# A change to a kernel

A Trainium2 kernel in raw Bass for eight cores. Each change is traced through the code before it is run; then its result is given, and at the end why.

## The inputs

From the reference program:

~~~python
kernel_name = 'mk_seq_preln_d1_jaxref_1024_bda8b1'
def setup_inputs(seed: int = 0):
    np.random.seed(seed)
    _w = jnp.asarray
    def _L0_attn_setup():
        import jax, jax.numpy as jnp
        import numpy as np
        N_HEADS = 1
        LATENT_DIM = 1024
        SCALE = 1.0 / float(np.sqrt(LATENT_DIM * N_HEADS))
        key = jax.random.key(seed)
        kx, kq, ko = jax.random.split(key, 3)
        B, S, D = (4, 4096, 1024)
        x = jax.random.normal(kx, (B, S, D), dtype=jnp.float32)
        w_qkv = jax.random.normal(kq, (3 * N_HEADS * (LATENT_DIM // N_HEADS), D), dtype=jnp.float32) * 0.02
        w_o = jax.random.normal(ko, (LATENT_DIM, N_HEADS * (LATENT_DIM // N_HEADS)), dtype=jnp.float32) * 0.02
        return {'x': x, 'w_qkv': w_qkv, 'w_o': w_o}
    _L0_attn_in = _L0_attn_setup()
    def _L0_ffn_setup():
        import jax, jax.numpy as jnp
        import numpy as np
        EPS = 1e-06
        LN_EPS = 1e-05
        def _absmean_core(W):
            gamma = jnp.mean(jnp.abs(W)) + EPS
            Ws = W / gamma
            Wq = jnp.sign(Ws) * jnp.minimum(jnp.round(jnp.abs(Ws)), 1.0)
            return (Wq, gamma)
        @jax.custom_vjp
        def absmean(W):
            return _absmean_core(W)[0]
        def _absmean_fwd(W):
            Wq, gamma = _absmean_core(W)
            return (Wq, gamma)
        def _absmean_bwd(gamma, g):
            return (g / gamma,)
        absmean.defvjp(_absmean_fwd, _absmean_bwd)
        def layernorm(x, w, b, eps=LN_EPS):
            mu = jnp.mean(x, axis=-1, keepdims=True)
            var = jnp.mean((x - mu) ** 2, axis=-1, keepdims=True)
            return (x - mu) * jax.lax.rsqrt(var + eps) * w + b
        key = jax.random.key(seed)
        k1, k2, k3 = jax.random.split(key, 3)
        d, h = (1024, 4096)
        B, T = (8, 2048)
        return {'x': jax.random.normal(k1, (B, T, d), jnp.float32), 'W_fc': jax.random.normal(k2, (h, d), jnp.float32), 'ln_w': jnp.ones((h,), jnp.float32), 'ln_b': jnp.zeros((h,), jnp.float32), 'W_proj': jax.random.normal(k3, (d, h), jnp.float32)}
    _L0_ffn_in = _L0_ffn_setup()
    _d = {
        "L0_attn_x": _L0_attn_in["x"],
        "L0_attn_w_qkv": _L0_attn_in["w_qkv"],
        "L0_attn_w_o": _L0_attn_in["w_o"],
        "L0_ffn_W_fc": _L0_ffn_in["W_fc"],
        "L0_ffn_ln_w": _L0_ffn_in["ln_w"],
        "L0_ffn_ln_b": _L0_ffn_in["ln_b"],
        "L0_ffn_W_proj": _L0_ffn_in["W_proj"],
    }
    _x0 = _d["L0_attn_x"]
    _d["L0_attn_x"] = jax.random.normal(jax.random.fold_in(jax.random.key(seed), 1), (16, 2048, 1024), dtype=_x0.dtype)
    del _x0
    return _d
~~~

## The kernel

This version passes the check below. Parts that the changes do not touch are left out, as marked.

~~~python
import numpy as np
import concourse.bass as bass
import concourse.mybir as mybir
from concourse.bass_utils import run_bass_kernel_spmd
from contextlib import ExitStack
F32 = mybir.dt.float32
I32 = mybir.dt.int32
I8 = mybir.dt.int8
BF16 = mybir.dt.bfloat16
F16 = mybir.dt.float16
F8 = mybir.dt.float8e4
AX = mybir.AxisListType.X
# ... lines 13 to 16 left out
D = 1024
H = 4096
NB = 8
NJ = 32
# ... lines 21 to 28 left out
N_QP0 = NJ - J_QP
NF = 3
LS = lambda b: 1024.0 if b <= NF else 256.0
# ... lines 32 to 35 left out
def build_nc():
# ... lines 37 to 53 left out
    ps = lambda n, w: es.enter_context(nc.psum_tensor(n, [128, w], F32))
    sem = lambda n: es.enter_context(nc.semaphore(n))
    top = [(nc.sbuf_base + 31) // 32 * 32]
    def at(n, shape, dt, offset):
        return nc.alloc_sbuf_tensor_at(n, shape, dt, offset=offset)
    def new(n, shape, dt, nbytes):
        o = top[0]
        top[0] += (nbytes + 31) // 32 * 32
        return at(n, shape, dt, o)
    with es:
        big = top[0]
        top[0] += 131072
        WF = at("WF", [128, NJ, D], F32, big)
        WO1 = at("WO1", [128, 4, D], F32, big + 114688)
        G = at("G", [128, NJ, 2, 512], F16, big)
        QP = at("QP", [128, NJ, D], F8, big + 65536)
        hi32 = big + 98304
        GG = at("GG", [128, 4 + NJ, 2, 256], F16, big)
        QS = at("QS", [128, 3, 16, 512], F8, big + 36864)
        U = at("U", [128, D], F32, hi32)
        AV = [at(f"AV{k}", [128, D], F32, hi32 + 4096 * (1 + k)) for k in range(2)]
        ATT1 = at("ATT1", [128, D], F32, hi32 + 12288)
        XE = [at(f"XE{k}", [128, D], F32, hi32 + 16384 + 4096 * k) for k in range(2)]
        TR = [at(f"TR{k}", [128, D], F32, hi32 + 24576 + 4096 * k) for k in range(2)]
        wv_at = top[0]
        QF = new("QF", [128, NJ, D], F8, 32768)
        WV = at("WV", [128, 8, D], F32, wv_at)
        lt_at = top[0]
        LT = new("LT", [128, 2, 8, 512], F16, 16384)
        WO0 = at("WO0", [128, 4, D], F32, lt_at)
        XRT = new("XR", [128, 4, D], F32, 16384)
        XR = [XRT[:, k, :] for k in range(4)]
        XR2 = [XRT[:, 2 * k:2 * k + 2, :].rearrange("p k d -> p (k d)") for k in range(2)]
        XS = [at(f"XS{n}", [128, D], F32, wv_at + 4096 * n) for n in range(8)]
        XS += [at(f"XS{8 + n}", [128, D], F32, lt_at + 4096 * n) for n in range(4)] + XR
        att0_at = top[0]
        ATT0 = new("ATT0", [128, D], F32, 4096)
        LTW = [at(f"LTW{k}", [128, 2, 4, 256], F16, o) for k, o in enumerate(
            [lt_at, lt_at + 4096, lt_at + 8192, lt_at + 12288, att0_at, hi32 + 20480, hi32 + 28672])]
        QUAD = XRT[:].rearrange("p k d -> p (k d)").rearrange("p (x c r) -> p x c r", c=8, r=32)
        B11, B12 = QUAD[:, 0:8, 0:4, :], QUAD[:, 8:16, 0:4, :]
        B21, B22 = QUAD[:, 0:8, 4:8, :], QUAD[:, 8:16, 4:8, :]
        T1 = TR[0][:].rearrange("p (x c r) -> p x c r", x=8, c=4)
        FACTOR = [B11, B21, B22, T1, B12, B11, B21]
        s_at = top[0]
        S1 = new("S1", [128, 512], F32, 2048)
        S2 = new("S2", [128, 512], F32, 2048)
# ... lines 101 to 107 stand in the diff
        ident16 = at("ident16", [128, 128], F16, i16_at)
        HL0 = [at("HLa", [128, 2, D], F16, gt_at), at("HLb", [128, 2, D], F16, s_at)]
        HL = lambda gr: HL0[gr % 2]
        ATT = [ATT0, ATT1]
        lnw = new("lnw_c", [128, 32], F32, 128)
        lnb = new("lnb_c", [128, 32], F32, 128)
        LW = new("LW", [128, NJ, 6], BF16, 384)
        ident = new("ident_c", [128, 128], F32, 512)
        small = new("small", [128, 188], F32, 752)
        _c = [0]
        def cols(n):
            a = _c[0]
            _c[0] += n
            return small[:, a:a + n]
        E32 = cols(32); one = cols(1); selu = cols(1); selv = cols(1)
        mx = cols(1); icc = cols(1); cc = cols(1)
# ... lines 124 to 126 left out
        vcol = cols(8); acol = cols(8); kcol = cols(1)
# ... lines 128 to 130 left out
        FB = ps("FB", 2048)
        PB = ps("PB", 2048)
        F = [FB[:, 512 * k:512 * k + 512] for k in range(4)]
        P = [PB[:, 1024 * k:1024 * k + 1024] for k in range(2)]
        GSQ = lambda c: P[1][:, 512 * (c % 2):512 * (c % 2) + 512] if c < NJ else GTQ[:, 2, :]
        fcb = lambda b: FB if b % 2 == 1 else PB
        oth = lambda b: PB if b % 2 == 1 else FB
        def pbank(b, tg):
            if b < NF:
                return P[tg % 2]
            half = 1024 * (tg % 2)
            return (oth if tg < 2 else fcb)(b)[:, half:half + 1024]
# ... lines 143 to 155 left out
        v_rc1 = sem("v_rc1"); v_v = sem("v_v"); v_a = sem("v_a"); v_wa = sem("v_wa"); v_att = sem("v_att")
# ... lines 157 to 159 left out
        v_hi = sem("v_hi"); v_rs = sem("v_rs"); v_s2 = sem("v_s2"); v_g = sem("v_g"); v_ev = sem("v_ev"); v_i16 = sem("v_i16")
        v_uv = sem("v_uv"); v_uvs = sem("v_uvs")
        v_rc3 = sem("v_rc3"); v_pf = sem("v_pf"); v_rest = sem("v_rest")
# ... lines 163 to 168 left out
        p_tr = sem("p_tr"); p_mx = sem("p_mx"); p_sv = sem("p_sv"); p_vb = sem("p_vb"); p_ab = sem("p_ab")
# ... lines 170 to 172 left out
        for b in range(1, NB):
# ... lines 174 to 189 left out
            return LTW[k][:, s, :, :].rearrange("p c (x r) -> p x c r", x=8)
        def landed(r):
            return d_ring[r % 4], 16 * (r // 4 + 1)
        def released(m):
            what, n = ring[m]
            if what == "ln2":
                return v_lo, n + 1
            if what == "att":
                return v_acc, n + 1
            return v_wa, 16 + n + 1
        v_cmb = sem("v_cmb"); v_s4 = sem("v_s4"); v_tt = sem("v_tt"); a_hw = sem("a_hw"); p_qa = sem("p_qa")
        p_p1 = sem("p_p1"); p_p2 = sem("p_p2"); p_p3 = sem("p_p3"); p_p4 = sem("p_p4")
        p_p5 = sem("p_p5"); p_p6 = sem("p_p6"); p_p7 = sem("p_p7")
        a_c1 = sem("a_c1"); a_c5 = sem("a_c5"); a_c6 = sem("a_c6")
        a_g1 = sem("a_g1"); a_g21 = sem("a_g21"); a_g22 = sem("a_g22"); a_q1 = sem("a_q1"); a_q2 = sem("a_q2")
        v_c11 = sem("v_c11"); v_c12 = sem("v_c12"); v_c22 = sem("v_c22")
# ... lines 206 to 211 stand in the diff
        @block.sync
        def _(sync):
            sync.dma_start(out=ident[:], in_=dident[:]).then_inc(d_cfg, 16)
            sync.dma_start(out=lnw[:], in_=dlnw[:]).then_inc(d_cfg, 16)
            sync.dma_start(out=lnb[:], in_=dlnb[:]).then_inc(d_cfg, 16)
            for n in range(16):
                if n < 12:
                    sync.dma_start(out=XS[n][:], in_=xg[XO[n], :, :]).then_inc(d_x[n], 16)
                else:
                    sync.dma_start(out=XS[n][:], in_=xg[XO[n], :, :]).then_inc(d_ring[n - 12], 16)
            for k in range(4):
                sync.wait_ge(p_sv, 2 * k + 2)
                sync.dma_start(out=WV[:, 2 * k:2 * k + 2, :],
                               in_=wvg[2 * k:2 * k + 2].rearrange("c p d -> p c d")).then_inc(d_wv[k], 16)
            for k in range(4):
                WO, h = (WO0, k) if k < 2 else (WO1, k - 2)
# ... lines 228 to 240 left out
            def move_out(gr):
# ... lines 242 to 244 left out
                sync.dma_start(out=dmv[gr % 4], in_=TR[gr % 2 if gr <= 4 * NF + 3 else 0][:]).then_inc(d_mw[gr % 2], 16)
# ... lines 246 to 281 left out
            for b in range(1, NB):
# ... lines 283 to 285 left out
                for gr in range(4 * b, 4 * b + 4) if b > NF else ():
                    move_out(gr)
                    move_in(gr)
                for gr in (4 * b, 4 * b + 2) if b <= NF else ():
# ... lines 290 to 296 left out
            for hh in range(2):
                sync.wait_ge(v_pf, 32 + hh)
                sync.dma_start(out=og[31, :, 512 * hh:512 * hh + 512],
                               in_=XE[0][:, 512 * hh:512 * hh + 512]).then_inc(d_last, 16)
            sync.wait_ge(d_last, 32)
        @block.gpsimd
        def _(gpsimd):
            gpsimd.wait_ge(v_rf, 31)
            for gr in range(2):
                gpsimd.dma_start(out=XE[gr][:], in_=xg[gr, :, :]).then_inc(d_xe[gr], 16)
            for gr in range(31):
                if gr < 3:
                    gpsimd.wait_ge(v_rest, gr + 1)
                else:
                    gpsimd.wait_ge(v_pf, gr + 1)
                k, m = xe_of(gr)
                gpsimd.dma_start(out=og[gr, :, :], in_=XE[k][:]).then_inc(d_out[k], 16)
                behind = gr + 2 if gr <= 10 and gr % 2 == 0 or gr < 10 else gr + 1
                if gr != 11:
                    gpsimd.wait_ge(d_out[k], 16 * m)
                    gpsimd.dma_start(out=XE[k][:], in_=xg[behind, :, :]).then_inc(d_xe[k], 16)
# ... lines 318 to 320 left out
        def _(scalar):
# ... lines 322 to 332 left out
            def factors_hi(b):
                w = b - NF - 1
                scalar.wait_ge(*moved(4 * b + 2))
                scalar.wait_ge(*moved(4 * b + 3))
                if w == 0:
                    scalar.wait_ge(p_fc, NJ * b)
# ... lines 339 to 409 left out
            for b in range(NF + 1):
                for j in range(NJ):
                    c = NJ * b + j
                    if b == 0 and j % 2 == 0 and j + LA < NJ:
                        sign_f(j + LA, 2)
                    scalar.wait_ge(p_fc, c + 1)
                    if b == 0 and c >= 3:
                        scalar.wait_ge(v_g, c - 2)
                    elif b >= 1:
                        scalar.wait_ge(v_g, c - 1)
# ... lines 420 to 438 left out
                    if b == NF and j == 12:
                        scalar.preload_act_table(AF.Sqrt)
                        ln2_r(NF + 1)
                        scalar.preload_act_table(AF.Gelu)
                if b == 0:
                    for u in range(N_QP0 - 1, NJ):
                        sign_p(u)
                if b == NF:
                    factors_hi(NF + 1)
# ... lines 448 to 452 left out
                else:
                    if b < NF:
                        ln2_r(b + 1)
                    stats(b)
                    if b < NF:
# ... lines 458 to 470 left out
            for b in range(NF + 1, NB):
                for s in range(8):
                    n = 8 * (b - NF - 1) + s
                    a_bank = halves(fcb(b)[:, 1024 + 512 * (n % 2):1536 + 512 * (n % 2)])
                    c_bank = halves(fcb(b)[:, 512:1024])
                    if s >= 1:
                        scalar.wait_ge(v_x1, n)
                        scalar.activation(out=C1, in_=C1, func=AF.Square).then_inc(a_q1, 1)
                    scalar.wait_ge(p_p1, n + 1)
                    if s == 0:
                        scalar.wait_ge(v_rs, b)
                    if n >= 1:
                        scalar.wait_ge(v_w1, n)
                    scalar.activation(out=C1[:, :, 0:256], in_=a_bank, func=AF.Copy).then_inc(a_c1, 1)
                    if s >= 1:
                        scalar.wait_ge(v_x2, n)
                        scalar.activation(out=C2[:], in_=C2[:], func=AF.Square).then_inc(a_q2, 1)
                    scalar.wait_ge(p_p6, n + 1)
                    scalar.activation(out=C1[:, :, 256:512], in_=a_bank, func=AF.Copy).then_inc(a_c6, 1)
# ... lines 490 to 497 stand in the diff
                        ln2_r(b + 1)
                        scalar.preload_act_table(AF.Gelu)
                    scalar.wait_ge(v_c22, n + 1)
                    scalar.activation(out=C2[:, :, 256:512], in_=C2[:, :, 256:512], func=AF.Gelu,
                                      scale=1.0 / LS(b)).then_inc(a_g22, 1)
                    scalar.wait_ge(v_c11, n + 1)
                    scalar.wait_ge(v_c12, n + 1)
                    scalar.activation(out=C1, in_=C1, func=AF.Gelu, scale=1.0 / LS(b)).then_inc(a_g1, 1)
                    scalar.wait_ge(p_p4, n + 1)
                    scalar.activation(out=C2[:, :, 0:256], in_=a_bank, func=AF.Gelu,
                                      scale=1.0 / LS(b)).then_inc(a_g21, 1)
                scalar.wait_ge(v_x1, n + 1)
                scalar.activation(out=C1, in_=C1, func=AF.Square).then_inc(a_q1, 1)
                scalar.wait_ge(v_x2, n + 1)
                scalar.activation(out=C2[:], in_=C2[:], func=AF.Square).then_inc(a_q2, 1)
                if b + 1 < NB:
# ... lines 514 to 516 left out
                if b + 1 < NB:
                    scalar.preload_act_table(AF.Gelu)
        @block.tensor
        def _(tensor):
            def spread(col, out, signal):
                last = None
                for c in range(8):
                    last = tensor.matmul(out=out[:, 128 * c:128 * c + 128],
                                         lhsT=col[:, c:c + 1].to_broadcast([128, 128]),
                                         rhs=ident[:], start=True, stop=True, skip_group_check=True)
                last.then_inc(signal, 1)
            def sums(b):
                tensor.wait_ge(v_rs, b + 1)
                rows = pscan.rearrange("p (k q a) -> p k q a", k=2, a=4)
                sbank = (FB if b < NF else fcb(b))[:, 1024:1536]
# ... lines 532 to 551 left out
            tensor.wait_ge(v_v, 1)
            spread(vcol, FB[:, 0:1024], p_vb)
            tensor.wait_ge(v_a, 1)
            spread(acol, FB[:, 0:1024], p_ab)
# ... lines 556 to 593 left out
            def proj_a(b, j, o):
                for tg in range(2):
                    last = None
                    for s in range(2):
                        for hh in range(2):
                            last = tensor.matmul(out=pbank(b, tg)[:, 512 * hh:512 * hh + 512],
                                                 lhsT=GG[:, o % 4, s, 128 * tg:128 * tg + 128],
                                                 rhs=QP[:, j, 512 * hh:512 * hh + 512],
                                                 start=(o == 0 and s == 0), stop=(o == 31 and s == 1),
                                                 skip_group_check=True)
                    if o == 31:
                        last.then_inc(p_proj, 1)
                    elif tg == 1:
                        last.then_inc(p_qa, 1)
            def proj_b(b, tg, j, o, part):
                last = None
                for s in range(2):
                    for hh in part:
                        last = tensor.matmul(out=pbank(b, tg)[:, 512 * hh:512 * hh + 512],
                                             lhsT=GG[:, 4 + j, s, 128 * (tg - 2):128 * (tg - 2) + 128],
                                             rhs=QP[:, j, 512 * hh:512 * hh + 512],
                                             start=(o == 0 and s == 0), stop=(o == 31 and s == 1),
                                             skip_group_check=True)
                if o == 31:
                    last.then_inc(p_proj, 1)
            for b in range(NF + 1):
                for j in range(NJ):
                    c = NJ * b + j
                    if j == 0:
# ... lines 623 to 628 left out
                        if b == 1:
                            tensor.wait_ge(v_uvs, 1)
                            tensor.wait_ge(v_pf, 3)
                        if b == 3:
                            tensor.wait_ge(v_att, 2)
                    if j == 2 and b >= 1:
                        tensor.wait_ge(v_rc3, b)
                    if b == 0 and j >= 1:
                        tensor.wait_ge(a_sf, j)
                    if c >= 4:
                        tensor.wait_ge(a_gelu, c - 3)
                    last = None
                    for d in range(8):
                        if b == 0 and j == 0 and d % 4 == 0:
                            tensor.wait_ge(a_s0, d // 4 + 1)
                        for s in range(2):
                            last = tensor.matmul(out=F[j % 4], lhsT=QF[:, j, 128 * d:128 * d + 128],
# ... lines 646 to 654 stand in the diff
                        tensor.wait_ge(v_gp, 1)
                        tensor.matmul(out=PB[:, 0:1], lhsT=ones, rhs=gsum,
                                      start=True, stop=True).then_inc(p_gp, 1)
                if b == 0:
                    O = [P[0], P[1], FB[:, 0:1024]]
                    def step_0(j, groups):
                        for tg in groups:
                            last = None
                            for s in range(2):
                                for hh in range(2):
                                    last = tensor.matmul(out=O[tg][:, 512 * hh:512 * hh + 512],
                                                         lhsT=G[:, j, s, 128 * tg:128 * tg + 128],
                                                         rhs=QP[:, j, 512 * hh:512 * hh + 512],
                                                         start=(j == 0 and s == 0), stop=(j == 31 and s == 1),
                                                         skip_group_check=True)
                            if j == 31:
                                last.then_inc(p_proj, 1)
                    for j in range(NJ):
                        tensor.wait_ge(v_g, j + 1)
                        tensor.wait_ge(a_sp, j + 1)
                        if j == 0:
                            step_0(j, (0,))
                            tensor.wait_ge(a_gelu, NJ)
                            step_0(j, (2,))
                        elif j == 1:
                            step_0(j, (0, 2))
                            tensor.wait_ge(v_s2, NJ)
# ... lines 682 to 689 left out
                    for j in range(NJ):
# ... lines 691 to 697 left out
                    tensor.wait_ge(v_pf, 1)
                    for j in range(NJ):
# ... lines 700 to 711 left out
                            tensor.wait_ge(v_uv, k + 1)
                            sel = (selu, selv)[k]
                            last = None
                            for hh in range(2):
                                last = tensor.matmul(out=F[2 + hh], lhsT=sel.to_broadcast([128, 128]),
                                                     rhs=AV[1][:, 512 * hh:512 * hh + 512],
                                                     start=True, stop=True, skip_group_check=True)
                            last.then_inc(p_uvs, 1)
                    continue
                if b == NF:
                    for o in range(12):
                        proj_b(b, 2, o, o, (0, 1))
                    for j in (30, 31):
                        tensor.wait_ge(v_g, NJ * b + j + 1)
                        proj_a(b, j, j)
                    sums(b)
# ... lines 728 to 734 stand in the diff
                    n = 4 * b + tg
                    tensor.wait_ge(v_pf, n if n == 4 else n - 1)
                    for part in [(0, 1)]:
                        last = None
                        for j in range(NJ):
                            if tg == 0:
                                tensor.wait_ge(v_g, NJ * b + j + 1)
                            for s in range(2):
                                for hh in part:
                                    last = tensor.matmul(out=P[tg % 2][:, 512 * hh:512 * hh + 512],
                                                         lhsT=G[:, j, s, 128 * tg:128 * tg + 128],
# ... lines 746 to 751 stand in the diff
                                    tensor.wait_ge(v_acc, 16)
                                    for hh in range(2):
                                        done = tensor.matmul(out=F[hh], lhsT=ones, rhs=ATT1[:, 512 * hh:512 * hh + 512],
# ... lines 755 to 766 stand in the diff
                if k == 2:
                    return QF[:, i, 512 + 128 * c:640 + 128 * c]
                if k == 3:
                    return QF[:, 16 + i, 128 * c:128 * c + 128]
                if k == 4:
                    return QF[:, 16 + i, 512 + 128 * c:640 + 128 * c]
                return QS[:, k - 5, i, 128 * c:128 * c + 128]
            RIGHT = {1: 0, 2: 1, 3: 2, 4: 6, 5: 3, 6: 5, 7: 4}
            for b in range(NF + 1, NB):
                d_bank, c_bank = fcb(b)[:, 0:512], fcb(b)[:, 512:1024]
                def product(k, s, bank, opens):
                    last = None
                    for h in range(2):
                        for c in range(4):
                            for t in range(2):
                                last = tensor.matmul(out=bank[:, 256 * h:256 * h + 256], lhsT=left(k, 2 * s + h, c),
# ... lines 783 to 786 left out
                N = 8 * (b - NF)
                for s in range(8):
                    n = 8 * (b - NF - 1) + s
                    a_bank = fcb(b)[:, 1024 + 512 * (n % 2):1536 + 512 * (n % 2)]
                    if s == 0:
                        tensor.wait_ge(v_lo, 4 * b + 4)
                        tensor.wait_ge(v_pf, 4 * b - 2)
                        if b == NF + 1:
                            tensor.wait_ge(v_cmb, 1)
                    if n >= 2:
                        tensor.wait_ge(a_g21, n - 1)
                    product(1, s, a_bank, True).then_inc(p_p1, 1)
                    if n >= 1:
                        tensor.wait_ge(v_c12, n)
                    product(5, s, c_bank, True).then_inc(p_p5, 1)
                    if s >= 1:
                        tensor.wait_ge(v_g1, n)
                        if s == 1:
                            tensor.wait_ge(v_pf, 4 * b)
                        proj_a(b, tile_of(4 * s - 4), 4 * s - 4)
                        proj_a(b, tile_of(4 * s - 3), 4 * s - 3)
# ... lines 808 to 822 stand in the diff
                    product(3, s, c_bank, False).then_inc(p_p3, 1)
                    tensor.wait_ge(v_c22, n + 1)
                    product(4, s, a_bank, False).then_inc(p_p4, 1)
                tensor.wait_ge(v_c11, N)
                tensor.wait_ge(v_c12, N)
                for o in range(12):
                    proj_b(b, 2, tile_of(o), o, (0, 1))
                tensor.wait_ge(v_g1, N)
                proj_a(b, tile_of(28), 28)
                proj_a(b, tile_of(29), 29)
                tensor.wait_ge(v_g2, N)
                proj_a(b, tile_of(30), 30)
                proj_a(b, tile_of(31), 31)
                sums(b)
                for o in range(12, NJ):
                    proj_b(b, 2, tile_of(o), o, (0, 1))
# ... lines 839 to 845 stand in the diff
            def group_stats(tile, out):
                vector.bn_stats(out=bnp[:, 0:6], in_=tile[:, 0:512])
                vector.bn_stats(out=bnp[:, 6:12], in_=tile[:, 512:1024])
                vector.drain()
                vector.bn_aggr(out=out, in_=bnp[:, 0:12])
            def split3(src, dst):
                vector.tensor_copy(out=dst(0), in_=src)
                vector.drain()
                vector.tensor_tensor(out=split[:], in0=src, in1=dst(0), op=OP.subtract)
                vector.drain()
                vector.tensor_copy(out=dst(1), in_=split[:])
                vector.drain()
                vector.tensor_tensor(out=dst(2), in0=split[:], in1=dst(1), op=OP.subtract)
            def attend(tile, row, col, c):
                return vector.scalar_tensor_tensor(out=tile, in0=tile, scalar=1.0, in1=row,
                                                   op0=OP.mult, op1=OP.mult, accum_out=col[:, c:c + 1])
            def ln2_l(b):
# ... lines 863 to 924 left out
            def stats(b):
                vector.wait_ge(p_stat, b + 1)
                sbank = (FB if b < NF else fcb(b))[:, 1024:1536]
# ... lines 928 to 938 left out
                vector.wait_ge(a_r3, b + 1)
                vector.tensor_scalar(out=r3c, in0=r3, scalar1=icc, scalar2=None, op0=OP.mult)
                vector.drain()
                vector.scalar_tensor_tensor(out=nmr, in0=m3, scalar=-1.0, in1=r3c, op0=OP.mult, op1=OP.mult)
                vector.drain()
            def first(gr, ps):
                xe = XE[gr % 2]
                vector.wait_ge(d_xe[gr % 2], 16 * (gr // 2 + 1))
                vector.wait_ge(p_proj, gr + 1)
                vector.scalar_tensor_tensor(out=xe[:], in0=ps, scalar=r3c[:, gr:gr + 1], in1=xe[:],
                                            op0=OP.mult, op1=OP.add).then_inc(v_pf, 1)
            def rest(gr):
                xe = XE[gr % 2]
                vector.drain()
                vector.scalar_tensor_tensor(out=xe[:], in0=U[:], scalar=nmr[:, gr:gr + 1], in1=xe[:],
                                            op0=OP.mult, op1=OP.add)
# ... lines 955 to 960 stand in the diff
                vector.wait_ge(d_xe[k], 16 * m)
                vector.scalar_tensor_tensor(out=xe[:], in0=U[:], scalar=nmr[:, tg:tg + 1], in1=xe[:],
                                            op0=OP.mult, op1=OP.add)
# ... lines 964 to 969 stand in the diff
                    vector.scalar_tensor_tensor(out=xe[:], in0=ps, scalar=r3c[:, tg:tg + 1], in1=xe[:],
                                                op0=OP.mult, op1=OP.add).then_inc(v_pf, 1)
                else:
                    for hh in range(2):
                        c = slice(512 * hh, 512 * hh + 512)
                        vector.wait_ge(p_proj, 32 + hh)
                        vector.scalar_tensor_tensor(out=xe[:, c], in0=ps[:, c], scalar=r3c[:, tg:tg + 1],
                                                    in1=xe[:, c], op0=OP.mult, op1=OP.add).then_inc(v_pf, 1)
            def second_batch(q):
                for g in range(4):
                    s, v = landed(at_ring[("att", 4 * q + g)])
                    vector.wait_ge(s, v)
                    group_stats(XR[at_ring[("att", 4 * q + g)] % 4], mv1[:, 2 * g:2 * g + 2])
                    vector.drain()
                mean = mv1.rearrange("p (g k) -> p g k", k=2)[:, :, 0]
                var = mv1.rearrange("p (g k) -> p g k", k=2)[:, :, 1]
# ... lines 986 to 1051 left out
            vector.tensor_scalar(out=ATT0[:], in0=FB[:, 0:1024], scalar1=kcol, scalar2=None, op0=OP.subtract)
            vector.drain()
            for c in range(8):
                vector.wait_ge(d_wv[c // 2], 16)
                attend(WV[:, c, :], ATT0[:], vcol, c).then_inc(v_wa, 1)
            vector.drain().then_inc(v_v, 1)
            vector.wait_ge(p_vb, 1)
            for c in range(8):
                vector.wait_ge(d_wo[c // 2], 16)
                attend((WO0 if c < 4 else WO1)[:, c % 4, :], FB[:, 0:1024], acol, c).then_inc(v_wa, 1)
            vector.drain().then_inc(v_a, 1)
            abs_f(0)
            vector.wait_ge(p_ab, 1)
            vector.tensor_copy(out=ATT0[:], in_=FB[:, 0:1024]).then_inc(v_att, 1)
# ... lines 1066 to 1121 left out
            def factors(b):
                w = b - NF - 1
# ... lines 1124 to 1150 left out
            def hi_of(b, o, j, src):
                at_all = 32 * (b - NF) + o
                if at_all >= 4:
                    if (at_all - 4) % 32 == 31:
                        vector.wait_ge(p_proj, 4 * (NF + (at_all - 4) // 32) + 2)
# ... lines 1156 to 1165 left out
            for b in range(NF):
                for j in range(NJ):
                    c = NJ * b + j
# ... lines 1169 to 1172 left out
                    if b == 0 and j % 2 == 0 and j + LA + 2 < NJ:
# ... lines 1174 to 1184 left out
                    vector.scalar_tensor_tensor(out=G[:, j, 1, :], in0=g, scalar=lnw[:, j:j + 1],
                                                in1=G[:, j, 0, :], op0=OP.mult, op1=OP.subtract).then_inc(v_g, 1)
# ... lines 1187 to 1202 left out
                if b == 0:
                    for u in range(N_QP0, NJ):
# ... lines 1205 to 1210 left out
                    vector.tensor_copy(out=AV[1][:], in_=FB[:, 1024:2048]).then_inc(v_uv, 1)
                    ln2_lo(4)
                    vector.wait_ge(p_uvs, 1)
                    vector.tensor_copy(out=U[:], in_=FB[:, 1024:2048]).then_inc(v_uv, 1)
                    ln2_lo(5)
                    vector.wait_ge(p_uvs, 2)
                    vector.tensor_copy(out=AV[1][:], in_=FB[:, 1024:2048]).then_inc(v_uvs, 1)
                    vector.drain()
                    vector.tensor_tensor(out=AV[0][:], in0=AV[1][:], in1=ATT0[:], op=OP.add)
                    ln2_lo(6)
                    ln2_lo(7)
                    rest(0)
                    rest(1)
                    first(2, FB[:, 0:1024])
                    rest(2)
                    epilogue(3)
                    continue
                ln2_l(b + 1)
# ... lines 1229 to 1236 stand in the diff
                    vector.wait_ge(p_svb, 1)
                    vector.tensor_copy(out=ATT1[:], in_=FB[:, 0:1024])
                    vector.drain()
                    for n in range(8):
                        s, v = landed(at_ring[("wa", n)])
# ... lines 1242 to 1250 stand in the diff
                if b == 2:
                    vector.wait_ge(p_vb, 2)
                    for n in range(8):
                        s, v = landed(at_ring[("wa", 8 + n)])
# ... lines 1255 to 1261 stand in the diff
                if b == 2:
                    vector.wait_ge(p_ab, 2)
                    vector.tensor_copy(out=ATT1[:], in_=FB[:, 0:1024]).then_inc(v_att, 1)
                    vector.drain()
                    vector.tensor_tensor(out=AV[1][:], in0=AV[1][:], in1=ATT1[:], op=OP.add)
                    vector.drain()
                epilogue(4 * b + 3)
            b = NF
            for j in range(NJ):
                c = NJ * b + j
                vector.wait_ge(a_gelu, c + 1)
                g = GT(c)
                hi_of(b, j, j, g).then_inc(v_hi, 1)
                vector.wait_ge(a_sq, c + 1)
                if j == 0:
                    vector.tensor_copy(out=S1[:], in_=g)
# ... lines 1278 to 1283 left out
                lo_of(j, j, g).then_inc(v_g, 1)
                if j < 16:
                    vector.tensor_tensor(out=QS[:, 0, j, :], in0=QF[:, 16 + j, 0:512], in1=QF[:, 16 + j, 512:1024],
                                         op=OP.add, saturate=False)
                    vector.tensor_tensor(out=QS[:, 2, j, :], in0=QF[:, j, 0:512], in1=QF[:, 16 + j, 0:512],
                                         op=OP.subtract, saturate=False)
                else:
                    i = j - 16
                    last = vector.tensor_tensor(out=QS[:, 1, i, :], in0=QS[:, 0, i, :], in1=QF[:, i, 0:512],
                                                op=OP.subtract, saturate=False)
                    if j == 31:
                        last.then_inc(v_cmb, 1)
                if j in (4, 6, 8, 10):
                    row_stats(b + 1, j // 2 - 2)
                if j in (14, 17, 20, 23):
                    row_apply(b + 1, (j - 14) // 3)
            rows_of_sums(GTQ)
            factors(b + 1)
            vector.wait_ge(v_cmb, 1)
            vector.wait_ge(p_fc, NJ * (b + 1))
# ... lines 1304 to 1311 stand in the diff
                    hi_of(b, o, tile_of(o), C[:, 0, :])
                    hi_of(b, o + 1, tile_of(o + 1), C[:, 1, :])
                    vector.drain()
                    lo_of(o, tile_of(o), C[:, 0, :])
                    return lo_of(o + 1, tile_of(o + 1), C[:, 1, :])
                def add(S, C, fresh):
                    if fresh:
                        vector.tensor_copy(out=S[:], in_=C[:, 0, :])
                    else:
                        vector.tensor_tensor(out=S[:], in0=S[:], in1=C[:, 0, :], op=OP.add)
                    vector.drain()
                    return vector.tensor_tensor(out=S[:], in0=S[:], in1=C[:, 1, :], op=OP.add)
                def second_half(s, n):
                    vector.wait_ge(a_g22, n + 1)
                    vector.wait_ge(a_g21, n + 1)
                    terms(s, 1, C2).then_inc(v_g2, 1)
                    vector.wait_ge(a_q1, n + 1)
                    add(S2, C1, s == 0).then_inc(v_w1, 1)
                    add(S1, C2, False).then_inc(v_x2, 1)
                def second_squares(n):
                    vector.wait_ge(a_q2, n + 1)
                    add(S2, C2, False).then_inc(v_w2, 1)
                halves = lambda bank: bank.rearrange("p (i t) -> p i t", i=2)
                d_bank, c_bank = halves(fcb(b)[:, 0:512]), halves(fcb(b)[:, 512:1024])
                for s in range(8):
                    n = 8 * (b - NF - 1) + s
                    a_bank = halves(fcb(b)[:, 1024 + 512 * (n % 2):1536 + 512 * (n % 2)])
                    if s >= 1:
                        second_half(s - 1, n - 1)
                    if b + 1 < NB and s >= 5:
                        row_apply(b + 1, s - 4)
                    vector.wait_ge(p_p2, n + 1)
                    vector.wait_ge(a_c1, n + 1)
                    vector.tensor_tensor(out=C1[:, :, 0:256], in0=d_bank, in1=C1[:, :, 0:256],
                                         op=OP.add).then_inc(v_c11, 1)
                    if s >= 1:
                        second_squares(n - 1)
                    if b + 1 < NB and s <= 3:
                        row_stats(b + 1, s)
                    vector.wait_ge(p_p7, n + 1)
# ... lines 1352 to 1357 stand in the diff
                    vector.wait_ge(a_c6, n + 1)
                    vector.tensor_tensor(out=C1[:, :, 256:512], in0=c_bank, in1=C1[:, :, 256:512],
                                         op=OP.add).then_inc(v_c12, 1)
                    vector.wait_ge(a_g1, n + 1)
                    terms(s, 0, C1).then_inc(v_g1, 1)
                    add(S1, C1, s == 0).then_inc(v_x1, 1)
                second_half(7, n)
                second_squares(n)
                rows_of_sums(GTQ)
# ... lines 1367 to 1374 stand in the diff
           L0_ffn_ln_b, L0_ffn_W_proj):
    global _NC_CACHE
    x = np.ascontiguousarray(np.asarray(L0_attn_x, dtype=np.float32))
    wv = np.ascontiguousarray(np.asarray(L0_attn_w_qkv, dtype=np.float32)[2048:3072, :])
    wo = np.ascontiguousarray(np.asarray(L0_attn_w_o, dtype=np.float32))
    wf = np.asarray(L0_ffn_W_fc, dtype=np.float32).reshape(16, 2, 128, 8, 128)
    wf = np.ascontiguousarray(wf.transpose(0, 4, 1, 3, 2)).reshape(16, 128, 2048)
    wp = np.ascontiguousarray(np.asarray(L0_ffn_W_proj, dtype=np.float32).T)
    lnw = np.ascontiguousarray(np.asarray(L0_ffn_ln_w, dtype=np.float32).reshape(32, 128).T)
    lnb = np.ascontiguousarray(np.asarray(L0_ffn_ln_b, dtype=np.float32).reshape(32, 128).T)
    ident = np.eye(128, dtype=np.float32)
    if _NC_CACHE is None:
        _NC_CACHE = build_nc()
    nc = _NC_CACHE
    in_maps = []
    for c in range(NCORES):
# ... lines 1391 to 1398 left out
~~~

## The check

Each version is built for the chip and then run in the instruction-level simulator with its race detector on. The run must end, and the outputs must be finite and agree with the reference within bounds. A version can fail by a data race, a semaphore race, a deadlock, NaN or inf, wrong values, a read of memory that it has not written, or a refusal by the build. The simulator fills memory that was never written with NaN and refuses most reads of bytes that still belong to an earlier tile.

## Change 1, to the kernel above

~~~diff
--- before.py
+++ after.py
@@ -101,7 +101,7 @@
         gt_at = top[0]
         GTQ = new("GTQ", [128, 3, 512], F32, 6144)
         C1 = GTQ[:, 0:2, :]
-        C2 = at("C2", [128, 2, 512], F32, hi32 + 4096)
+        C2 = at("C2", [128, 2, 512], F32, big + 61440)
         GT = lambda c: GTQ[:, c % 3 if c < NJ else c % 2, :]
         i16_at = gt_at + 4096
         split = at("split", [128, 32], F32, i16_at + 512)
@@ -206,6 +206,8 @@
         v_g1 = sem("v_g1"); v_g2 = sem("v_g2"); v_x1 = sem("v_x1"); v_x2 = sem("v_x2"); v_w1 = sem("v_w1"); v_w2 = sem("v_w2")
         def tile_of(o):
             return 16 * (o % 4 // 2) + 2 * (o // 4) + o % 2
+        def last_tile(b, o):
+            return o if b == NF else tile_of(o)
         def xe_of(gr):
             return (0, gr - 5) if gr >= 4 * NF else (gr % 2, gr // 2 + 1)
         block = es.enter_context(nc.Block())
@@ -490,8 +492,6 @@
                     scalar.wait_ge(p_p5, n + 1)
                     if n >= 1:
                         scalar.wait_ge(v_w2, n)
-                    else:
-                        scalar.wait_ge(v_pf, 4 * b)
                     scalar.activation(out=C2[:, :, 256:512], in_=c_bank, func=AF.Copy).then_inc(a_c5, 1)
                     if s == 4 and b + 1 < NB:
                         scalar.preload_act_table(AF.Sqrt)
@@ -646,9 +646,10 @@
                                                  rhs=LT[:, s, d, :],
                                                  start=(d == 0 and s == 0), stop=(d == 7 and s == 1))
                     last.then_inc(p_fc, 1)
-                    if b == NF and j >= 2:
-                        if j == 2:
+                    if b == NF and j >= 3:
+                        if j == 3:
                             tensor.wait_ge(v_pf, 4 * NF)
+                            proj_a(NF, 0, 0)
                         tensor.wait_ge(v_g, c - 1)
                         proj_a(NF, j - 2, j - 2)
                     if b == 0 and j == J_GP:
@@ -728,7 +729,7 @@
                     for o in range(12, NJ):
                         proj_b(b, 2, o, o, (0, 1))
                     tensor.wait_ge(v_rc3, b + 1)
-                    for o in range(NJ):
+                    for o in range(NJ - 2):
                         proj_b(b, 3, o, o, (0, 1))
                     continue
                 for tg in range(4):
@@ -746,6 +747,12 @@
                                                          rhs=QP[:, j, 512 * hh:512 * hh + 512],
                                                          start=(j == 0 and s == 0), stop=(j == 31 and s == 1),
                                                          skip_group_check=True)
+                            if b == 2 and tg == 2 and j == 8:
+                                tensor.wait_ge(v_v, 2)
+                                spread(vcol, FB[:, 0:1024], p_vb)
+                            if b == 2 and tg == 3 and j == 12:
+                                tensor.wait_ge(v_a, 2)
+                                spread(acol, FB[:, 0:1024], p_ab)
                             if tg == 0 and j == J_SUM:
                                 sums(b)
                                 if b == 2:
@@ -755,12 +762,6 @@
                                                              start=True, stop=True)
                                     done.then_inc(p_svb, 1)
                         last.then_inc(p_proj, 1)
-                    if b == 2 and tg == 1:
-                        tensor.wait_ge(v_v, 2)
-                        spread(vcol, FB[:, 0:1024], p_vb)
-                    if b == 2 and tg == 2:
-                        tensor.wait_ge(v_a, 2)
-                        spread(acol, FB[:, 0:1024], p_ab)
             def left(k, i, c):
                 if k == 1:
                     return QF[:, i, 128 * c:128 * c + 128]
@@ -808,15 +809,19 @@
                     if n >= 1:
                         tensor.wait_ge(v_c11, n)
                     product(2, s, d_bank, True).then_inc(p_p2, 1)
+                    if s >= 1:
+                        tensor.wait_ge(v_g2, n)
+                        proj_a(b, tile_of(4 * s - 2), 4 * s - 2)
                     tensor.wait_ge(a_c1, n + 1)
                     product(6, s, a_bank, False).then_inc(p_p6, 1)
                     if s >= 1:
-                        tensor.wait_ge(v_g2, n)
-                        proj_a(b, tile_of(4 * s - 2), 4 * s - 2)
+                        proj_a(b, tile_of(4 * s - 1), 4 * s - 1)
+                    else:
+                        proj_b(b - 1, 3, last_tile(b - 1, 30), 30, (0, 1))
                     tensor.wait_ge(a_c6, n + 1)
                     product(7, s, a_bank, False).then_inc(p_p7, 1)
-                    if s >= 1:
-                        proj_a(b, tile_of(4 * s - 1), 4 * s - 1)
+                    if s == 0:
+                        proj_b(b - 1, 3, last_tile(b - 1, 31), 31, (0, 1))
                     tensor.wait_ge(a_c5, n + 1)
                     if n == 0:
                         tensor.wait_ge(v_s4, 1)
@@ -839,7 +844,7 @@
                 tensor.wait_ge(v_rc3, b + 1)
                 tensor.wait_ge(a_g21, N)
                 for part in [(0,), (1,)] if b == NB - 1 else [(0, 1)]:
-                    for o in range(NJ):
+                    for o in range(NJ if b == NB - 1 else NJ - 2):
                         proj_b(b, 3, tile_of(o), o, part)
         @block.vector
         def _(vector):
@@ -955,6 +960,9 @@
                 vector.drain()
                 vector.tensor_tensor(out=xe[:], in0=xe[:], in1=AV[0][:], op=OP.add).then_inc(v_rest, 1)
             def epilogue(gr):
+                epilogue_x(gr)
+                epilogue_p(gr)
+            def epilogue_x(gr):
                 tg, b = gr % 4, gr // 4
                 k, m = xe_of(gr)
                 xe = XE[k]
@@ -964,6 +972,9 @@
                 vector.drain()
                 vector.tensor_tensor(out=xe[:], in0=xe[:], in1=AV[b // 4][:], op=OP.add)
                 vector.drain()
+            def epilogue_p(gr):
+                tg, b = gr % 4, gr // 4
+                xe = XE[xe_of(gr)[0]]
                 ps = P[0] if gr == 3 else pbank(b, tg)
                 if gr < 31:
                     vector.wait_ge(p_proj, gr + 1)
@@ -1229,8 +1240,7 @@
                 stats(b)
                 for g in range(4):
                     ln2_lo(4 * b + 4 + g)
-                if b != 2:
-                    epilogue(4 * b)
+                epilogue(4 * b)
                 if b == 1:
                     second_batch(0)
                 if b == 2:
@@ -1242,9 +1252,7 @@
                         vector.wait_ge(s, v)
                         attend(XR[at_ring[("wa", n)] % 4][:], ATT1[:], vcol, n).then_inc(v_wa, 1)
                     vector.drain().then_inc(v_v, 1)
-                    epilogue(4 * b)
-                if b != 2:
-                    epilogue(4 * b + 1)
+                epilogue(4 * b + 1)
                 if b == 1:
                     second_batch(1)
                     second_batch(2)
@@ -1255,7 +1263,6 @@
                         vector.wait_ge(s, v)
                         attend(XR[at_ring[("wa", 8 + n)] % 4][:], FB[:, 0:1024], acol, n).then_inc(v_wa, 1)
                     vector.drain().then_inc(v_a, 1)
-                    epilogue(4 * b + 1)
                 epilogue(4 * b + 2)
                 if b == 1:
                     second_batch(3)
@@ -1304,8 +1311,9 @@
             vector.tensor_tensor(out=QF[:, 16:32, 0:512], in0=QF[:, 0:16, 512:1024], in1=QS[:, 1, :, :],
                                  op=OP.subtract, saturate=False).then_inc(v_s4, 1)
             stats(b)
-            for tg in range(4):
+            for tg in range(3):
                 epilogue(4 * b + tg)
+            epilogue_x(4 * b + 3)
             for b in range(NF + 1, NB):
                 def terms(s, half, C):
                     o = 4 * s + 2 * half
@@ -1352,6 +1360,8 @@
                     vector.wait_ge(a_c5, n + 1)
                     vector.tensor_tensor(out=C2[:, :, 256:512], in0=a_bank, in1=C2[:, :, 256:512],
                                          op=OP.add).then_inc(v_c22, 1)
+                    if s == 0:
+                        epilogue_p(4 * b - 1)
                     if b + 1 < NB and s == 4:
                         row_apply(b + 1, 0)
                     vector.wait_ge(p_p3, n + 1)
@@ -1367,8 +1377,11 @@
                 if b + 1 < NB:
                     factors(b + 1)
                 stats(b)
-                for tg in range(4):
+                for tg in range(3):
                     epilogue(4 * b + tg)
+                epilogue_x(4 * b + 3)
+                if b == NB - 1:
+                    epilogue_p(4 * b + 3)
     return nc
 _NC_CACHE = None
 def kernel(L0_attn_x, L0_attn_w_qkv, L0_attn_w_o, L0_ffn_W_fc, L0_ffn_ln_w,
~~~

### Trace

**1. Diff, in order.**
- `C2` moves from `hi32 + 4096` to `big + 61440`.
- `last_tile` is added.
- ScalarE drops `scalar.wait_ge(v_pf, 4 * b)` before the first copy into `C2` of each phase with `n == 0`.
- TensorE, `b == NF`: the condition becomes `j >= 3`; `proj_a(NF, 0, 0)` is issued at `j == 3`, beside `proj_a(NF, j - 2, j - 2)`; touches `GG`, PB, `v_pf`, `v_g`, `p_qa`.
- TensorE, `b == NF`: the `tg = 3` projection stops after o = 29.
- TensorE, `b == 2`: both `spread` calls move into the projection loops (FB 0:1024; `v_v`, `v_a`, `p_vb`, `p_ab`).
- TensorE, b of 4 and up: `proj_a` for 4s-2 and 4s-1 moves earlier; o = 30, 31 of the preceding block's `tg = 3` run at s = 0.
- TensorE: the tail loop is shortened except for b = 7.
- VectorE: `epilogue` is split into `epilogue_x` and `epilogue_p`; block 2's epilogues are reordered; `epilogue_p(4 * b - 1)` is placed at s = 0; block 7 calls it itself.

**2. Placement of `C2`.** `GG` is 36 x 2 x 256 x 2 = 36864 bytes, `QS` is 24576 bytes and ends at 61440, and `C2` takes 4096 bytes up to 65536, where `QP` starts. `G` (65536 bytes) overlaps it in tiles 30 and 31. Those tiles are last read by the block 2 projections. The first write to `C2` follows `scalar.wait_ge(p_p5, n + 1)`, which TensorE signals long after. The Trainium skill states that matmuls start and complete in program order, so that line closes the overlap.

**3. The dropped wait.** The old `C2` lay exactly on `AV[0]` (both at `hi32 + 4096`), read by `epilogue(15)`. With the new address that reason is gone. The copy reads `c_bank`, PB 512:1024 for b = 4, ordered by `p_p5`. Nothing remains there for `v_pf` to protect.

**4. `proj_a(NF, 0, 0)` at j = 3.** It reads `lhsT=GG[:, o % 4, s, ...]`, so `GG[:, 0]`, for both s. Who writes those bytes? VectorE in block 3: `hi_of(b, j, j, g).then_inc(v_hi, 1)` then `lo_of(j, j, g).then_inc(v_g, 1)`. The bodies of these helpers are partly left out, but `proj_a` needs their output, and `v_g` is the count the consumers wait on. Each block adds 32, so tile 0 of block 3 brings `v_g` to 97.

The old code at j = 2 had c = 98 and ran `tensor.wait_ge(v_g, c - 1)`, that is 97, before tile 0's product. In the new order at j = 3 (c = 99):
- `tensor.wait_ge(v_pf, 4 * NF)`: 12
- `proj_a(NF, 0, 0)`
- `tensor.wait_ge(v_g, c - 1)`: 98
- `proj_a(NF, 1, 1)`

The wait for 98 would cover tiles 0 and 1, but it stands after tile 0's matmuls.

**5. Does another wait imply `v_g >= 97`?** `v_pf` = 12 is signalled by `epilogue(11)`, the last call of VectorE's b = 2 iteration. VectorE reaches the block 3 loop only after that, so this wait gives the wrong direction.

At j = 3 TensorE also passed `tensor.wait_ge(a_gelu, c - 3)`, which is 96: the Gelu of c = 95, the last tile of block 2. ScalarE's wait for that c is `v_g >= c - 1 = 94`. The printed waits at j = 0 and j = 2 are `v_att` 2 and `v_rc3` 3, both signalled for earlier work. Part of the j = 0 setup is left out, but tile 0 cannot be complete there: its `a_gelu` 97 follows TensorE's own `p_fc` 97, issued after that setup. At j = 1 and j = 2 the `a_gelu` waits are for 94 and 95. Hence no printed wait orders VectorE's writes of `GG[:, 0]` before this read.

What are the bytes then? `GG` lies over `G`, filled in block 2, so before VectorE's writes the bytes hold finite old values, not unwritten memory. VectorE meanwhile writes the same SBUF bytes. The Trainium skill says the engines are unsynchronised and that unsynced access to the same memory is a hazard. This is an unordered read and write, whatever the timing.

**6. The moved spreads in block 2.** TensorE at tg = 2 waits `v_pf` 9, then at j = 8 waits `v_v` 2. VectorE does `epilogue(8)` (needs `p_proj` 9), the `p_svb` work, `v_v`, then `epilogue(9)` (needs `p_proj` 10, already issued), then waits `p_vb` 2, which that spread gives. At tg = 3, `v_pf` 10 follows `epilogue(9)`; `v_a` 2 follows the `p_vb` work; VectorE then does `epilogue(10)` and waits `p_ab` 2. No cycle. The spreads write FB 0:1024 while the projections accumulate in PB, so no open group is cleared, and `v_v`/`v_a` follow VectorE's reads of FB.

**7. Deferred o = 30, 31.** For b = 3, `pbank(3, 3)` is FB 1024:2048, while block 4 products use PB, so the open sums survive s = 0. `proj_b(b - 1, 3, last_tile(b - 1, 31), 31, (0, 1))` raises `p_proj` to 16 before TensorE waits `a_c5`. VectorE at s = 0 does c11, c22, then `epilogue_p(15)` with `p_proj` 16, and needs nothing later from TensorE. TensorE at s = 1 waits `v_pf` 16 before `proj_a` opens FB 1024:2048 again.

`GG[:, 34:36]` must stay intact meanwhile. VectorE's `terms(0, 0, C1)` comes after `epilogue_p`, and `tile_of(30)` = 30, `tile_of(31)` = 31 are rewritten only at s = 7. Both counts close this.

**8. Earlier `proj_a` at s >= 1.** It waits `v_g2` n, raised by `second_half(s - 1, n - 1)` at the head of VectorE's s trip, from `a_g22`, `a_g21` and `a_q1`, all fed by earlier products. VectorE needs only `p_p2` next, already issued. At b = 7 the full loop runs and `epilogue_p(31)` waits 32 and 33, as counted.

**9. Weighing.** The deferral, the new `C2` address and the spreads hold. The failing place is `proj_a(NF, 0, 0)`, placed above its `v_g` wait. It exists on every schedule as a missing ordering. Old values in one tile's product could also spoil the results on a chip, but the race detector should meet the unordered read of `GG[:, 0]` in block 3 before any output comparison. The forecast is a data race on `GG` between TensorE's read and VectorE's writes.

Verdict before the run: it fails with a data race (chance of passing: 4 in 100).

### Result

The version failed with a data race.

~~~text
RaceCondition: Single-core race (core 0)
READ(GG_47) without proper synchronization with prior op WRITE(GG_47) which is DVE instruction #846, but this READ is only synchronized with DVE instructions through #845.
Prior Instruction I-14925 : DVE TensorScalarPtr out=[dt.float16@GG_47_set:[[18432, 128], [2048, 2], [1, 256]]] in=[dt.float32@GTQ_84_set:[[1536, 128], [1, 512]], dt.float32@lnw_c_90_set:[[32, 128], [1, 1]]] op0=AluOpType.mult reverse0=False op1=AluOpType.bypass reverse1=False apply_transpose=False is_tensor_scalar_addr=False is_scalar_tensor_tensor=False is_tensor_tensor_scan=False negate_second_output=False  update:S[v_hi]++1
Current Instruction I-6270 :  PE Matmult out=[dt.float32@PB_set:[[2048, 128], [1, 512]]] in=[dt.float8e4@QP_46_set:[[32768, 128], [1, 512]], dt.float16@GG_47_set:[[18432, 128], [1, 128]]] start_tensor_calc=True stop_tensor_calc=False tile_size=(128, 128) tile_position=(0, 0) 
~~~

## Trying a fix

Steps 4 and 5 found this fault. The PE Matmult I-6270 is the opening product of `proj_a(NF, 0, 0)`; DVE #846, I-14925, writes `GG` and raises `v_hi`, yet PE is ordered only through #845. Tile 0 needs `v_g` at 97 before its product, and this wait is the repair.

~~~diff
--- before.py
+++ after.py
@@ -650,4 +650,5 @@
                         if j == 3:
                             tensor.wait_ge(v_pf, 4 * NF)
+                            tensor.wait_ge(v_g, c - 2)
                             proj_a(NF, 0, 0)
                         tensor.wait_ge(v_g, c - 1)
~~~

At j = 3, c is 99, so the new wait is for 97, raised by the `lo_of` of tile 0, after its `hi_of` on the same engine. It cannot deadlock: that tile needs `p_fc` 97, already issued, and the first four slots of `GG` need no earlier `p_qa`. Tile 1 keeps its wait for 98. The remaining risk is a second fault in the deferred o = 30, 31 or in left-out lines that use `v_pf`; the printed counts there hold. Chance of passing: 87 in 100.

The patched version passed the check.

The run confirms that the wait for `v_g` 97 closes the race and that the check finds no second fault; the patched version was not run on a chip. The patch cures the fault and adds no order beyond tile 0's need. It gives up no part of the change, and no other printed place needs it. "It cannot deadlock" rested partly on left-out lines of `hi_of`; the run ended.

## Why change 1 failed

A read is ordered after a write on another engine when a wait for the write's count stands above the read. That rule follows from the message and the code's order. Before the change, the wait for 97 at `j == 2` stood above tile 0's product. The Trainium skill's overview adds that engines run in parallel unless a semaphore joins them, so a chip could multiply old bytes of `GG` (not run).

The trace in hindsight. The trace's forecast was right, by the true cause. Steps 4 and 5 decided it: the counts 97, 98, 12 and 96 recompute.

Step 8 is false in "from `a_g22`, `a_g21` and `a_q1`": in `second_half`, `v_g2` is raised by `terms(s, 1, C2)` after only the first two waits, and `a_q1` is waited for afterwards. Step 8 also says that VectorE "needs only `p_p2` next"; it needs `a_c1` too.

Step 4 rested on the left-out bodies of `hi_of` and `lo_of`; the message confirms a `GG` write that updates `v_hi`. Step 5 noted left-out lines at j = 0; the message settles that point, since it finds nothing that orders the read after this write. The patched version keeps the new `C2`, the moved spreads and the deferred products, so its pass fits what steps 2, 3, 6 and 7 conclude about them, for the simulator only; no run tested any of them alone.

To carry over. When a product is moved relative to the waits around it, check that a wait that covers its operand's writes, directly or through another engine, still stands above its first matmul. A neighbouring wait on a different count, here `v_pf`, may be met before the operand's writes begin.
